# A change to a kernel

A Trainium2 kernel in Tile for eight cores. Each change is traced through the code before it is run; then its result is given, and at the end why.

## The reference

~~~python
import numpy as np
import jax
import jax.numpy as jnp
def _softmax(x, axis=-1):
    return jax.nn.softmax(x, axis=axis)
def _gelu(x):
    return jax.nn.gelu(x, approximate=True)
def _silu(x):
    return jax.nn.silu(x)
def _sigmoid(x):
    return jax.nn.sigmoid(x)
def _layernorm(x, axis=-1, eps=1e-05):
    m = jnp.mean(x, axis=axis, keepdims=True)
    v = jnp.var(x, axis=axis, keepdims=True)
    return (x - m) / jnp.sqrt(v + eps)
def _scatter_add(tgt, idx, src, axis=0):
    return tgt.at[idx].add(src)
def _segment_sum(src, seg, n):
    return jax.ops.segment_sum(src, seg, n)
kernel_name = 'mk_seq_preln_d1_jaxref_r2_58f5d5'
def setup_float32(seed: int=0):
    np.random.seed(seed)
    _w = jnp.asarray
    def _L0_attn_setup():
        import jax, jax.numpy as jnp
        import numpy as np
        import math
        HIDDEN = 1024
        NUM_HEADS = 16
        HEAD_DIM = HIDDEN // NUM_HEADS
        BATCH = 2
        SEQ = 2048
        BLOCK = 128
        TOPK = 64
        NEG = -1000000000.0
        def _split_heads(x):
            n, t, _ = x.shape
            return x.reshape(n, t, NUM_HEADS, HEAD_DIM).transpose(0, 2, 1, 3)
        def _local_attention(q, k, v):
            n, h, t, d = q.shape
            nb = t // BLOCK
            half = BLOCK // 2
            qb = q.reshape(n, h, nb, BLOCK, d)
            win = jnp.arange(nb)[:, None] * BLOCK - half + jnp.arange(2 * BLOCK)[None, :]
            valid = (win >= 0) & (win < t)
            winc = jnp.clip(win, 0, t - 1)
            kb = k[:, :, winc, :]
            vb = v[:, :, winc, :]
            scores = jnp.einsum('nhbqd,nhbkd->nhbqk', qb, kb) / math.sqrt(d)
            scores = jnp.where(valid[None, None, :, None, :], scores, NEG)
            probs = jax.nn.softmax(scores, axis=-1)
            ctx = jnp.einsum('nhbqk,nhbkd->nhbqd', probs, vb)
            return ctx.reshape(n, h, t, d)
        def _global_index(q):
            n, h, t, d = q.shape
            norm = jnp.linalg.norm(q, axis=-1)
            _, top_idx = jax.lax.top_k(norm, TOPK - 2)
            bos = jnp.zeros((n, h, 1), jnp.int32)
            eos = jnp.full((n, h, 1), t - 1, jnp.int32)
            return jnp.concatenate([bos, top_idx.astype(jnp.int32), eos], axis=-1)
        key = jax.random.key(0)
        ks = jax.random.split(key, 7)
        s = 1.0 / math.sqrt(HIDDEN)
        return {'hidden_states': jax.random.normal(ks[0], (BATCH, SEQ, HIDDEN), jnp.float32), 'Wq': jax.random.normal(ks[1], (HIDDEN, HIDDEN), jnp.float32) * s, 'bq': jnp.zeros((HIDDEN,), jnp.float32), 'Wk': jax.random.normal(ks[2], (HIDDEN, HIDDEN), jnp.float32) * s, 'bk': jnp.zeros((HIDDEN,), jnp.float32), 'Wv': jax.random.normal(ks[3], (HIDDEN, HIDDEN), jnp.float32) * s, 'bv': jnp.zeros((HIDDEN,), jnp.float32)}
    _L0_attn_in = _L0_attn_setup()
    def _L0_ffn_setup():
        import jax, jax.numpy as jnp
        import numpy as np
        key = jax.random.key(0)
        k1, k2, k3, k4 = jax.random.split(key, 4)
        B, S, D_IN, D_OUT = (4, 2048, 1024, 1024)
        x = jax.random.normal(k1, (B, S, D_IN), dtype=jnp.float32)
        weight = jax.random.normal(k2, (D_OUT, D_IN), dtype=jnp.float32) * 0.02
        scale_weight = jax.random.uniform(k3, (D_OUT,), dtype=jnp.float32, minval=0.5, maxval=1.5)
        bias = jax.random.normal(k4, (D_OUT,), dtype=jnp.float32) * 0.02
        return {'x': x, 'weight': weight, 'scale_weight': scale_weight, 'bias': bias}
    _L0_ffn_in = _L0_ffn_setup()
    _d = {'L0_attn_hidden_states': _L0_attn_in['hidden_states'], 'L0_attn_Wq': _L0_attn_in['Wq'], 'L0_attn_bq': _L0_attn_in['bq'], 'L0_attn_Wk': _L0_attn_in['Wk'], 'L0_attn_bk': _L0_attn_in['bk'], 'L0_attn_Wv': _L0_attn_in['Wv'], 'L0_attn_bv': _L0_attn_in['bv'], 'L0_ffn_weight': _L0_ffn_in['weight'], 'L0_ffn_scale_weight': _L0_ffn_in['scale_weight'], 'L0_ffn_bias': _L0_ffn_in['bias']}
    _x0 = _d['L0_attn_hidden_states']
    _d['L0_attn_hidden_states'] = jax.random.normal(jax.random.fold_in(jax.random.key(0), 1), (4, 1024, 1024), dtype=_x0.dtype)
    del _x0
    return _d
def reference_float32(L0_attn_hidden_states, L0_attn_Wq, L0_attn_bq, L0_attn_Wk, L0_attn_bk, L0_attn_Wv, L0_attn_bv, L0_ffn_weight, L0_ffn_scale_weight, L0_ffn_bias):
    def _L0_attn_ref(hidden_states, Wq, bq, Wk, bk, Wv, bv):
        import jax, jax.numpy as jnp
        import numpy as np
        import math
        HIDDEN = 1024
        NUM_HEADS = 16
        HEAD_DIM = HIDDEN // NUM_HEADS
        BATCH = 2
        SEQ = 2048
        BLOCK = 128
        TOPK = 64
        NEG = -1000000000.0
        def _split_heads(x):
            n, t, _ = x.shape
            return x.reshape(n, t, NUM_HEADS, HEAD_DIM).transpose(0, 2, 1, 3)
        def _local_attention(q, k, v):
            n, h, t, d = q.shape
            nb = t // BLOCK
            half = BLOCK // 2
            qb = q.reshape(n, h, nb, BLOCK, d)
            win = jnp.arange(nb)[:, None] * BLOCK - half + jnp.arange(2 * BLOCK)[None, :]
            valid = (win >= 0) & (win < t)
            winc = jnp.clip(win, 0, t - 1)
            kb = k[:, :, winc, :]
            vb = v[:, :, winc, :]
            scores = jnp.einsum('nhbqd,nhbkd->nhbqk', qb, kb) / math.sqrt(d)
            scores = jnp.where(valid[None, None, :, None, :], scores, NEG)
            probs = jax.nn.softmax(scores, axis=-1)
            ctx = jnp.einsum('nhbqk,nhbkd->nhbqd', probs, vb)
            return ctx.reshape(n, h, t, d)
        def _global_index(q):
            n, h, t, d = q.shape
            norm = jnp.linalg.norm(q, axis=-1)
            _, top_idx = jax.lax.top_k(norm, TOPK - 2)
            bos = jnp.zeros((n, h, 1), jnp.int32)
            eos = jnp.full((n, h, 1), t - 1, jnp.int32)
            return jnp.concatenate([bos, top_idx.astype(jnp.int32), eos], axis=-1)
        q = _split_heads(hidden_states @ Wq + bq)
        k = _split_heads(hidden_states @ Wk + bk)
        v = _split_heads(hidden_states @ Wv + bv)
        n, h, t, d = q.shape
        ctx = _local_attention(q, k, v)
        idx = _global_index(q)
        qg = jnp.take_along_axis(q, idx[..., None], axis=-2)
        g_scores = jnp.einsum('nhqd,nhkd->nhqk', qg, k) / math.sqrt(d)
        g_probs = jax.nn.softmax(g_scores, axis=-1)
        g_ctx = jnp.einsum('nhqk,nhkd->nhqd', g_probs, v)
        bn = jnp.arange(n)[:, None, None]
        bh = jnp.arange(h)[None, :, None]
        ctx = ctx.at[bn, bh, idx].set(g_ctx)
        out = ctx.transpose(0, 2, 1, 3).reshape(n, t, h * d)
        return out
    def _L0_ffn_ref(x, weight, scale_weight, bias):
        import jax, jax.numpy as jnp
        import numpy as np
        w = weight * scale_weight[:, None]
        out = jnp.einsum('bsi,oi->bso', x, w) + bias
        return out
    x = L0_attn_hidden_states
    x = x + _L0_attn_ref(_layernorm(x, axis=-1), L0_attn_Wq, L0_attn_bq, L0_attn_Wk, L0_attn_bk, L0_attn_Wv, L0_attn_bv)
    x = x + _L0_ffn_ref(_layernorm(x, axis=-1), L0_ffn_weight, L0_ffn_scale_weight, L0_ffn_bias)
    return x
_drawn_inputs = setup_float32
def setup_float32(seed=0):
    import zlib
    import numpy as np
    out = dict(_drawn_inputs(seed))
    spreads = {'L0_attn_bq': (0.0, 0.531), 'L0_attn_bk': (0.0, 0.8), 'L0_attn_bv': (0.0, 0.1)}
    factors = {'L0_ffn_bias': 3.761}
    for name, (base, spread) in spreads.items():
        noise = np.random.default_rng([zlib.crc32(name.encode()), seed]).standard_normal(out[name].shape)
        drawn = base * np.exp(spread * noise) if base else spread * noise
        out[name] = jnp.asarray(drawn.astype(out[name].dtype))
    for name, factor in factors.items():
        out[name] = (out[name] * factor).astype(out[name].dtype)
    return out
def setup_inputs():
    return {k: jnp.asarray(v).astype(jnp.bfloat16) for k, v in setup_float32(0).items()}
def reference(**inputs):
    out = reference_float32(**{k: v.astype(jnp.float32) for k, v in inputs.items()})
    return jax.tree.map(lambda v: v.astype(jnp.bfloat16), out)
~~~

## The kernel

This version passes the check below.

~~~python
import concourse.bass as bass
from concourse import mybir
from concourse.masks import make_identity
from concourse.libnrt import (
    PhysicalAddress,
    get_dma_mask_from_physical,
    logical_to_physical_core_id,
)
F32 = mybir.dt.float32
BF = mybir.dt.bfloat16
ALU = mybir.AluOpType
ACT = mybir.ActivationFunctionType
AX = mybir.AxisListType
GROUP = [list(range(8))]
HEADS = ("core_b", "hbm")
def input_shard_spec():
    return {
        "L0_attn_hidden_states": ("core_a", HEADS, None),
        "L0_attn_Wq": (None, HEADS),
        "L0_attn_Wk": (None, HEADS),
        "L0_attn_Wv": (None, HEADS),
        "L0_attn_bq": (HEADS,),
        "L0_attn_bk": (HEADS,),
        "L0_ffn_weight": (HEADS, None),
        "L0_ffn_scale_weight": (HEADS,),
    }
def kernel(tc, ins, outs):
    nc = tc.nc
    x = ins["L0_attn_hidden_states"]
    out = outs[0]
    P = 128
    with (
        tc.sbuf_pool(name="const", bufs=1) as cp,
        tc.sbuf_pool(name="work", bufs=1) as wp,
        tc.sbuf_pool(name="stream", bufs=3) as sp,
        tc.psum_pool(name="psum", bufs=2) as pp,
        tc.tile_pool(name="dram", bufs=1, space=bass.MemoryType.DRAM) as dp,
    ):
        def ps(tag, shape, dt, bufs):
            return pp.tile(shape, dt, name=tag, tag=tag, bufs=bufs)
        ident = cp.tile([P, P], BF, name="ident")
        make_identity(nc, ident[:])
        strip = cp.tile([P, 64], BF, name="strip")
        nc.vector.memset(strip[:], 0.0)
        for s in range(2):
            nc.vector.memset(strip[64 * s : 64 * s + 64, 31 + s : 32 + s], 1.0)
        pfx = cp.tile([32, 32], BF, name="pfx")
        forced = cp.tile([32, 256], F32, name="forced")
        iota1 = cp.tile([P, 64], BF, name="iota1")
        mhalf = cp.tile([P, 8], F32, name="mhalf")
        nc.vector.memset(mhalf[:], -0.5)
        warm = cp.tile([P, 8], F32, name="warm")
        nc.scalar.activation(warm[:], mhalf[:], ACT.Exp)
        W = {}
        for k in "qkv":
            W[k] = cp.tile([P, 8, 256], BF, name="w" + k)
        def load_w(k, eng=nc.sync):
            eng.dma_start(out=W[k][:], in_=ins["L0_attn_W" + k].rearrange("(a p) c -> p a c", p=P))
        xo = [[cp.tile([P, 1024], BF, name=f"xo{p}{t}") for t in range(2)] for p in range(2)]
        for p in range(2):
            for t in range(2):
                nc.sync.dma_start(out=xo[p][t][:], in_=x[p, t * P : (t + 1) * P, :])
        load_w("q")
        brow = cp.tile([P, 2, 2], BF, name="brow")
        with nc.allow_non_contiguous_dma(reason="small bias columns"):
            nc.sync.dma_start(out=brow[:, 0, :], in_=ins["L0_attn_bq"].rearrange("(m p) -> p m", p=P))
            nc.sync.dma_start(out=brow[:, 1, :], in_=ins["L0_attn_bk"].rearrange("(m p) -> p m", p=P))
        bcol = cp.tile([P, 2, 2], F32, name="bcol")
        bvb = sp.tile([P, 1024], BF, name="bvb", tag="bias", bufs=1)
        scl_b = cp.tile([P, 2], BF, name="scl_b")
        scl = cp.tile([P, 2], F32, name="scl")
        with nc.allow_non_contiguous_dma(reason="scale columns"):
            nc.sync.dma_start(out=scl_b[:], in_=ins["L0_ffn_scale_weight"].rearrange("(a p) -> p a", p=P))
        wn = sp.tile([P, 2, 1024], BF, name="wn", tag="t4", bufs=3)
        nc.sync.dma_start(out=wn[:], in_=ins["L0_ffn_weight"].rearrange("(t p) c -> p t c", p=P))
        def ln_stats(src):
            st = sp.tile([P, 2, 6], F32, name="st")
            for c in range(2):
                nc.vector.bn_stats(st[:, c, :], src[:, c * 512 : (c + 1) * 512])
            mv = sp.tile([P, 2], F32, name="mv")
            nc.vector.bn_aggr(mv[:], st[:])
            rs2 = sp.tile([P, 1], F32, name="rs2")
            nc.vector.tensor_scalar(mv[:, 1:2], mv[:, 1:2], 1e-5, None, op0=ALU.add)
            nc.gpsimd.tensor_tensor(rs2[:], mv[:, 1:2], mhalf[:, 0:1], op=ALU.pow)
            return mv, rs2
        def ln_apply(src, dst, st, eng=nc.vector):
            mv, rs2 = st
            eng.tensor_scalar(dst, src, mv[:, 0:1], rs2[:, 0:1], op0=ALU.subtract, op1=ALU.mult)
        def transpose8(src, dst3, eng):
            tp = ps("tp", [P, 8, P], BF, 2)
            for a in range(8):
                nc.tensor.transpose(tp[:, a, :], src[:, a * P : (a + 1) * P], ident[:])
            if eng == 2:
                nc.scalar.copy(dst3[:, 0:4], tp[:, 0:4])
                nc.vector.tensor_copy(dst3[:, 4:8], tp[:, 4:8])
            elif eng == 0:
                nc.vector.tensor_copy(dst3, tp[:])
            else:
                nc.scalar.copy(dst3, tp[:])
        QK = sp.tile([P, 8, 1024], BF, name="QK", tag="QK", bufs=1)
        KA1 = cp.tile([65, 4, 1024], BF, name="KA1")
        QAs = [[QK[0:65, 2 * m : 2 * m + 2, :] for m in range(2)],
               [W[k][0:65].rearrange("p a c -> p (a c)").rearrange("p (h q) -> p h q", h=2) for k in "qk"]]
        KAs = [QK[0:65, 4:8, :], KA1[:]]
        pts = [[cp.tile([P, 4, 2, P], BF, name=f"pt{t}{i}") for i in range(2)] for t in range(2)]
        VAs = [cp.tile([P, 8, 4, 65], BF, name=f"VA{i}") for i in range(2)]
        gblk = [cp.tile([P, P], BF, name=f"gblk{i}") for i in range(2)]
        def vkeys(j):
            return slice(j * P - 64, j * P + 64)
        def big(name):
            return sp.tile([P, 8, 1024], BF, name=name, tag="big", bufs=3)
        xnT = {}
        QT = [wp.tile([P, 2, 1024], BF, name=f"QT{i}") for i in range(2)]
        KT = [wp.tile([P, 2, 1024], BF, name=f"KT{i}") for i in range(2)]
        ul = {}
        q2s = [None, None]
        nmx = [wp.tile([P, 4, 8], BF, name=f"nmx{i}") for i in range(2)]
        def group(arm):
            root = arm.logical - arm.logical % 4
            return arm.logical % 4, [logical_to_physical_core_id(root + d) for d in range(4)]
        def ports(src, dst):
            return get_dma_mask_from_physical(src, dst)
        def spread(jobs, ns):
            for arm in tc.SwitchCoreId([mybir.EngineType.Pool], n=128):
                r, peers = group(arm)
                me = int(arm) % 128
                pas = [PhysicalAddress.from_phys(q) for q in peers]
                waits = []
                for sem, dst, pieces, acquire in jobs:
                    srcs = [pieces(d) for d in range(4)]
                    if srcs[0] is srcs[1]:
                        mask = ports(me, me)
                        for q in peers:
                            mask &= ports(me, q)
                        ts = [bass.RemoteDMATransfer(
                            dma_engine_mask=mask, src=srcs[0],
                            dsts=[bass.Dst(dst(r), rid=pa.rid, pnc=pa.pnc, write_sem=sem.sem) for pa in pas])]
                        inc = 4 * bin(mask).count("1")
                    else:
                        ts = []
                        inc = 0
                        for d in range(4):
                            ts.append(bass.RemoteDMATransfer(
                                dma_engine_mask=ports(me, peers[d]) & (0x1111 << d), src=srcs[d],
                                dst=bass.Dst(dst(r), rid=pas[d].rid, pnc=pas[d].pnc, write_sem=sem.sem)))
                            inc += bin(ports(peers[d], me) & (0x1111 << r)).count("1")
                    tcc.remote_dma_fused(ts)
                    waits.append((sem, inc, acquire))
                for sem, inc, acquire in waits:
                    tcc.wait_inc(sem, inc, acquire=acquire if isinstance(acquire, list) else [acquire],
                                 expected_ns=ns)
        def keep_warm(src, n):
            acc = ps("sc", [P, 512], F32, 2)
            for _ in range(n):
                nc.tensor.matmul(acc[:], ident[:], src, start=True, stop=True)
        xns = {}
        def own_stats(p, t):
            xns[p, t] = ln_stats(xo[p][t][:])
        def own_apply(p, t):
            xn = sp.tile([P, 1024], BF, name="xn", tag="xn", bufs=2)
            ln_apply(xo[p][t][:], xn[:], xns[p, t])
            xns[p, t] = xn
        def share_x(p):
            jobs = []
            for t in range(2):
                stg = sp.tile([P, 8, P], BF, name="stg", tag="stg", bufs=3)
                transpose8(xns[p, t][:], stg[:], 1 - t)
                jobs.append((xsem[2 * p + t], lambda r, t=t: xnT[p, t][:, r, :, :], lambda d, v=stg[:]: v, xnT[p, t][:]))
            spread(jobs, 7000)
        def scale_w():
            nc.scalar.copy(scl[:], scl_b[:])
            for t in range(2):
                nc.scalar.activation(wn[:, t, :], wn[:, t, :], ACT.Copy, scale=scl[:, t : t + 1])
        def share_w():
            jobs = []
            for t in range(2):
                stg = sp.tile([P, 8, P], BF, name="stg", tag="stg", bufs=3)
                transpose8(wn[:, t, :], stg[:], 1)
                jobs.append((wsem[t], lambda r, t=t: wTd[r // 2][:, 2 * (r % 2) + t, :, :], lambda d, v=stg[:]: v,
                             [wTd[0][:], wTd[1][:]]))
            spread(jobs, 8000)
        def proj(p, k, bi, dst):
            for o in range(4):
                t, m = (o % 2, o // 2) if k == "k" else (o // 2, o % 2)
                if True:
                    acc = ps("mm", [P, 512], F32, 2)
                    accv = acc[:].rearrange("p (r q) -> p r q", q=P)
                    for a in range(8):
                        nc.tensor.matmul(accv, W[k][:, a, m * P : (m + 1) * P], xnT[p, t][:, :, a, :],
                                         start=a == 0, stop=a == 7)
                        if k == "k" and p and a % 2 and a < 7:
                            yield
                    tv = dst[:, m, :].rearrange("p (r u q) -> p u r q", u=2, q=P)[:, t]
                    nc.scalar.activation(tv, accv, ACT.Identity, bias=bcol[:, bi, m : m + 1])
                    if k == "q":
                        qv = q2s[p][:, m, :].rearrange("p (r u q) -> p u r q", u=2, q=P)[:, t]
                        nc.scalar.activation(qv, accv, ACT.Square, bias=bcol[:, bi, m : m + 1])
                    yield
        def alloc_q2(p):
            q2s[p] = sp.tile([P, 2, 1024], BF, name="q2", tag="t4", bufs=3)
        def do_q(p):
            return proj(p, "q", 0, QT[p])
        def qa(p, m):
            for s in range(2):
                nc.sync.dma_start(out=QAs[p][m][0:64, s, :], in_=QT[p][64 * s : 64 * s + 64, m, :])
        def do_k(p):
            return proj(p, "k", 1, KT[p])
        def ka(p, m):
            for s in range(2):
                nc.sync.dma_start(out=KAs[p][0:64, 2 * m + s, :], in_=KT[p][64 * s : 64 * s + 64, m, :])
        def do_v(p):
            for j in range(8):
                acc = ps("tp" if (p, j) == (1, 6) else "mm", [P, 512], F32, 2)
                for a in range(8):
                    for s in range(2):
                        blk = (7 * s if j == 0 else j - 1 + s)
                        lo = 64 * s if j == 0 else 64 - 64 * s
                        nc.tensor.matmul(acc[64 * s : 64 * s + 64, 0:256], xnT[p, blk % 2][:, blk // 2, a, lo : lo + 64],
                                         W["v"][:, a, :], start=a == 0, stop=a == 7)
                nc.scalar.copy(VAs[p][:, j, :, 0:64], acc[:, 0:256].rearrange("p (h d) -> p h d", d=64))
                yield
        def pass1(p, ms=(0, 1)):
            for m in ms:
                for i in range(4):
                    accs = [ps("sc", [P, 512], F32, 2), ps("gs", [P, 512], F32, 2)]
                    for bb in range(2):
                        b = 2 * i + bb
                        for s in range(2):
                            q = QT[p][64 * s : 64 * s + 64, m, b * P : (b + 1) * P]
                            o = accs[s][:, bb * 256 : (bb + 1) * 256]
                            kk = KT[p][64 * s : 64 * s + 64, m, :]
                            if b == 0:
                                nc.tensor.matmul(o[:, 64:256], q, kk[:, 0:192], start=True, stop=True)
                                nc.tensor.matmul(o[:, 0:64], q, kk[:, 0:64], start=True, stop=True)
                            elif b == 7:
                                nc.tensor.matmul(o[:, 0:192], q, kk[:, 832:1024], start=True, stop=True)
                                nc.tensor.matmul(o[:, 192:256], q, kk[:, 960:1024], start=True, stop=True)
                            else:
                                nc.tensor.matmul(o, q, kk[:, b * P - 64 : b * P + 192], start=True, stop=True)
                    for s in range(2):
                        nc.vector.tensor_reduce(nmx[p][:, 2 * m + s, 2 * i : 2 * i + 2],
                                                accs[s][:].rearrange("p (b k) -> p b k", k=256),
                                                axis=AX.X, op=ALU.max, negate=True)
                    yield
                maxrow(p, m)
        def maxrow(p, m):
            tpm = ps("tp", [P, 8, P], BF, 2)
            nc.tensor.transpose(tpm[0:16, 0, :], nmx[p][:, 2 * m : 2 * m + 2, :].rearrange("p h b -> p (h b)"),
                                ident[:])
            nmT = sp.tile([16, P], BF, name="nmT", bufs=2)
            nc.vector.tensor_copy(nmT[:], tpm[0:16, 0, :])
            nmTs[p, m] = nmT
        nmTs = {}
        def put_max(p, m):
            nc.sync.dma_start(out=QAs[p][m][64:65, :, :].rearrange("o h (b q) -> o (h b) q", q=P),
                              in_=nmTs[p, m][:])
        def pass2(p, h, t):
            VA = VAs[p]
            QA, KA = QAs[p][h // 2], KAs[p]
            pt = pts[t][h % 2]
            for i in range(2):
                acc = ps("sc", [P, 512], F32, 2)
                for c in range(4):
                    b = 4 * i + 2 * (c // 2) + t
                    j = b + c % 2
                    o = acc[:, c * P : (c + 1) * P]
                    q = QA[:, h % 2, b * P : (b + 1) * P]
                    ks = min(max(j * P - 64, 0), 896)
                    nc.tensor.matmul(o, KA[:, h, ks : ks + P], q, start=True, stop=True)
                pv2 = pt[:].rearrange("p a k q -> p (a k q)")[:, i * 512 : (i + 1) * 512]
                if i == t:
                    e = slice(0, P) if t == 0 else slice(3 * P, 4 * P)
                    f = slice(P, 4 * P) if t == 0 else slice(0, 3 * P)
                    hp = slice(64 * t, 64 * t + 64)
                    nc.scalar.activation(pv2[hp, e], acc[hp, e], ACT.Exp, scale=0.125)
                    nc.scalar.activation(pv2[:, f], acc[:, f], ACT.Exp, scale=0.125)
                else:
                    nc.scalar.activation(pv2, acc[:], ACT.Exp, scale=0.125)
            yield
            pvb = ps("mm", [P, 512], F32, 2)
            pv = pvb[:, 0:260].rearrange("p (b d) -> p b d", d=65)
            for r in range(4):
                b = 2 * r + t
                for c in range(2):
                    j = (b + c) % 8
                    nc.tensor.matmul(pv[:, r, :], pt[:, r, c, :], VA[:, j, h, :], start=c == 0, stop=c == 1)
            if p not in ul:
                ul[p] = sp.tile([P, 8, 256], BF, name=f"ul{p}", tag="ul", bufs=1)
            rv = sp.tile([P, 4, 1], F32, name="rv")
            nc.vector.reciprocal(rv[:], pv[:, :, 64:65])
            nc.vector.tensor_tensor(rv[:], rv[:], byt(nmk[:, p, :, h], t), op=ALU.mult)
            nc.vector.tensor_tensor(byt(ul[p][:], t)[:, :, h * 64 : h * 64 + 64], pv[:, :, 0:64],
                                    rv[:].to_broadcast([P, 4, 64]), op=ALU.mult)
            yield
        def byt(v, t):
            return v.rearrange("p (r u) c -> p r u c", u=2)[:, :, t]
        def norms():
            n2 = wp.tile([32, 256], F32, name="n2")
            acc = ps("mm", [P, 512], F32, 2)
            k = 0
            for p in range(2):
                for m in range(2):
                    for c in range(4):
                        o = 8 * c + 4 * p + 2 * m
                        nc.tensor.matmul(acc[0:32, 0:256], strip[:, 31 - o : 63 - o],
                                         q2s[p][:, m, c * 256 : (c + 1) * 256], start=k == 0, stop=k == 15)
                        k += 1
            nc.scalar.copy(n2[:], acc[0:32, 0:256])
            return n2
        idf = cp.tile([64, 64], F32, name="idf")
        rkT = wp.tile([P, 2, 8, 4, 1], BF, name="rkT")
        nmk = wp.tile([P, 2, 8, 4, 1], F32, name="nmk")
        def topk(n2):
            nw = [wp.tile([32, 256], F32, name=f"nw{i}") for i in range(2)]
            def rounds(src, dst):
                for r in range(8):
                    nc.vector.max(dst[:, r * 8 : r * 8 + 8], src[:])
                    if r < 7:
                        nc.vector.match_replace(nw[r % 2][:], dst[:, r * 8 : r * 8 + 8], src[:], -1.0)
                        src = nw[r % 2]
                    yield
            c64 = wp.tile([32, 64], F32, name="c64")
            yield from rounds(n2, c64)
            tc1 = ps("gs", [P, 512], F32, 2)
            nc.tensor.transpose(tc1[0:64, 0:32], c64[:], idf[0:32, 0:32])
            cT = wp.tile([64, 4, 4, 8], F32, name="cT")
            nc.vector.tensor_copy(cT[:], tc1[0:64, 0:32].rearrange("k (c r) -> k c r", r=8).unsqueeze(2)
                                  .to_broadcast([64, 4, 4, 8]))
            tc2 = ps("gs", [P, 512], F32, 2)
            cand = tc2[0:32, 0:256]
            for c in range(4):
                nc.tensor.transpose(cand[:, 64 * c : 64 * c + 64],
                                    cT[:, c].rearrange("k q r -> k (q r)"), idf[:])
            yield
            m8 = wp.tile([32, 64], F32, name="m8")
            yield from rounds(cand, m8)
            mask = nw[0]
            nc.vector.scalar_tensor_tensor(mask[:], n2[:], m8[:, 61:62], forced[:], op0=ALU.is_ge, op1=ALU.max)
            rank = nw[1]
            nc.vector.tensor_tensor_scan(rank[:], mask[:], mask[:], 0.0, op0=ALU.add, op1=ALU.max)
            cnt = wp.tile([32, 1], BF, name="cnt")
            nc.vector.tensor_copy(cnt[:], rank[:, 255:256])
            acc = ps("gs", [P, 512], F32, 2)
            nc.tensor.matmul(acc[0:32, 0:1], pfx[:], cnt[:], start=True, stop=True)
            off = wp.tile([32, 1], F32, name="off")
            nc.vector.tensor_copy(off[:], acc[0:32, 0:1])
            nc.vector.scalar_tensor_tensor(rank[:], rank[:], off[:, 0:1], mask[:], op0=ALU.add, op1=ALU.mult)
            rk = wp.tile([32, 256], BF, name="rk")
            nc.vector.scalar_tensor_tensor(rk[:], rank[:], 64.0, rank[:], op0=ALU.is_le, op1=ALU.mult)
            tpr = ps("tp", [P, 8, P], BF, 2)
            for f in range(2):
                nc.tensor.transpose(tpr[:, f, 0:32], rk[:, f * P : (f + 1) * P], ident[0:32, 0:32])
            for p in range(2):
                nc.vector.tensor_copy(rkT[:, p, :, :, 0].rearrange("q (c f) h -> q f c h", f=2),
                                      tpr[:, 0:2, 0:32].rearrange("q f (c u h) -> q u f c h", u=2, h=4)[:, p])
            nc.vector.tensor_scalar(nmk[:], rkT[:], 0.0, None, op0=ALU.is_equal)
            yield
        Ss = {}
        def onehot(p, m, eng):
            hs = slice(2 * m, 2 * m + 2)
            if p not in Ss:
                Ss[p] = sp.tile([P, 8, 4, 64], BF, name=f"S{p}", tag="S", bufs=1)
            eng.tensor_tensor(Ss[p][:, :, hs], rkT[:, p, :, hs].to_broadcast([P, 8, 2, 64]),
                              iota1[:].unsqueeze(1).unsqueeze(1).to_broadcast([P, 8, 2, 64]), op=ALU.is_equal)
        STs = {}
        def qtok(p, m):
            tpq = ps("tp", [P, 8, P], BF, 2)
            for b in range(8):
                nc.tensor.transpose(tpq[:, b, :], QT[p][:, m, b * P : (b + 1) * P], ident[:])
            Qk = sp.tile([P, 8, P], BF, name="Qk", bufs=4)
            nc.scalar.copy(Qk[:], tpq[:])
            Qks[p, m] = Qk
            yield
        Qks = {}
        def late(i):
            if not lates:
                lates.append(sp.tile([P, 8, 1024], BF, name="late", tag="QK", bufs=1))
            return lates[0][:, i, :]
        lates = []
        fbbs = []
        def s_t(p, S, m):
            tps = ps("tp", [P, 8, P], BF, 2)
            for b in range(8):
                nc.tensor.transpose(tps[:, b, :], S[:, b, 2 * m : 2 * m + 2, :].rearrange("p h g -> p (h g)"),
                                    ident[:])
            if p:
                ST = late(6 + m).rearrange("p (a q) -> p a q", q=P)
            else:
                ST = sp.tile([P, 8, P], BF, name="ST", bufs=2)[:]
            nc.scalar.copy(ST, tps[:])
            return ST
        def global_a(p, m):
            S = Ss[p]
            Qk = Qks[p, m]
            qg = ps("mm", [P, 512], F32, 2)
            for b in range(8):
                nc.tensor.matmul(qg[:, 0:128], Qk[:, b, :],
                                 S[:, b, 2 * m : 2 * m + 2, :].rearrange("p h g -> p (h g)"),
                                 start=b == 0, stop=b == 7)
            QgT = sp.tile([P, 64], BF, name="QgT", bufs=2)
            for s in range(2):
                nc.vector.tensor_copy(QgT[64 * s : 64 * s + 64, :], qg[64 * s : 64 * s + 64, 64 * s : 64 * s + 64])
            yield
            ST = s_t(p, S, m)
            yield
            gm = sp.tile([P, 2], F32, name="gm", bufs=2)
            accs = []
            for n in range(2):
                acc = ps("gs", [P, 512], F32, 2)
                accs.append(acc)
                for s in range(2):
                    hp = slice(64 * s, 64 * s + 64)
                    nc.tensor.matmul(acc[hp, :], QgT[hp, :], KT[p][hp, m, n * 512 : (n + 1) * 512],
                                     start=True, stop=True)
                nc.vector.tensor_reduce(gm[:, n : n + 1], acc[:], axis=AX.X, op=ALU.max)
            gn = sp.tile([P, 1], F32, name="gn", bufs=2)
            nc.vector.tensor_scalar(gn[:], gm[:, 0:1], gm[:, 1:2], -0.125, op0=ALU.max, op1=ALU.mult)
            yield
            Pg = sp.tile([P, 1024], BF, name="Pg", bufs=2)
            gs = sp.tile([P, 2], F32, name="gs", bufs=2)
            for n in range(2):
                nc.scalar.activation(Pg[:, n * 512 : (n + 1) * 512], accs[n][:], ACT.Exp, bias=gn[:, 0:1],
                                     scale=0.125, accum_out=gs[:, n : n + 1])
            yield
            tpg = ps("tp", [P, 8, P], BF, 2)
            for j in range(8):
                if j == 0:
                    for s in range(2):
                        nc.tensor.transpose(tpg[64 * s : 64 * s + 64, 0, :], Pg[:, 960 * s : 960 * s + 64], ident[:])
                else:
                    nc.tensor.transpose(tpg[:, j, :], Pg[:, vkeys(j)], ident[:])
            PgT = sp.tile([P, 8, P], BF, name="PgT", bufs=2)
            nc.scalar.copy(PgT[:], tpg[:])
            gt = sp.tile([P, 1], F32, name="gt", bufs=2)
            nc.vector.tensor_tensor(gt[:], gs[:, 0:1], gs[:, 1:2], op=ALU.add)
            gr = sp.tile([P, 1], F32, name="gr", bufs=2)
            nc.vector.reciprocal(gr[:], gt[:])
            yield
            gc = ps("mm", [P, 512], F32, 2)
            for j in range(8):
                nc.tensor.matmul(gc[:, 0:128].rearrange("p (h d) -> p h d", d=64), PgT[:, j, :],
                                 VAs[p][:, j, 2 * m : 2 * m + 2, 0:64], start=j == 0, stop=j == 7)
            gb2 = gblk2[p][m]
            for s in range(2):
                hp = slice(64 * s, 64 * s + 64)
                nc.vector.tensor_scalar(gb2[hp, hp], gc[hp, hp], gr[hp, :], None, op0=ALU.mult)
            STs[p, m] = (ST, gb2)
            yield
        gblk2 = [gblk, [cp.tile([P, P], BF, name=f"gblkb{i}") for i in range(2)]]
        xbv = xo
        def addb():
            for p in range(2):
                for t in range(2):
                    nc.gpsimd.tensor_tensor(xbv[p][t][:], xo[p][t][:], bvb[:], op=ALU.add)
                    yield
        def combine(p, t):
            snd = sp.tile([P, 4, 256], BF, name="snd", tag="stg", bufs=3)
            for m in range(2):
                ST, gb2 = STs[p, m]
                sc = ps("mm", [P, 512], F32, 2)
                for r in range(4):
                    nc.tensor.matmul(sc[:, r * P : (r + 1) * P], ST[:, 2 * r + t, :], gb2[:], start=True, stop=True)
                nc.vector.tensor_tensor(snd[:, :, m * P : (m + 1) * P], sc[:].rearrange("p (b f) -> p b f", f=P),
                                        byt(ul[p][:], t)[:, :, m * P : (m + 1) * P], op=ALU.add)
                yield
            spread([(csem[2 * p + t], lambda r: rcv[p][t][:, r, :], lambda d: snd[:, d, :], rcv[p][t][:])], 4000)
        wT = []
        def prep_w():
            for i in range(2):
                wT.append(sp.tile([P, 4, 8, P], BF, name=f"wT{i}", tag="xnT", bufs=4))
                nc.sync.dma_start(out=wT[i][:], in_=wTd[i][:])
        def ffn_in(p, j):
            x1t = late(0) if j else sp.tile([P, 1024], BF, name="x1t", bufs=1)[:]
            eng = nc.vector if p and j else nc.gpsimd
            eng.tensor_tensor(x1t, rcv[p][j][:].rearrange("p r f -> p (r f)"), xbv[p][j][:], op=ALU.add)
            yield
            st = ln_stats(x1t)
            yield
            xn2 = sp.tile([P, 1024], BF, name="xn2", tag="xn", bufs=2)
            if p or j:
                ln_apply(x1t, xn2[:], st)
            else:
                mv, rs2 = st
                nb = sp.tile([P, 1], F32, name="nb")
                nc.vector.tensor_scalar(nb[:], mv[:, 0:1], rs2[:, 0:1], -1.0, op0=ALU.mult, op1=ALU.mult)
                nc.scalar.activation(xn2[:], x1t, ACT.Identity, bias=nb[:, 0:1], scale=rs2[:, 0:1])
            ffst[p, j] = [xn2]
            yield
            x1b = sp.tile([P, 1024], F32, name="x1b", tag="t4", bufs=3)
            nc.gpsimd.tensor_tensor(x1b[:], x1t, fbbs[0][:], op=ALU.add)
            ffst[p, j].append(x1b)
            yield
        ffst = {}
        obs = {}
        NEAR = (4, 5, 6, 7)
        def ffn_tile(p, j):
            xn2 = ffst[p, j][0]
            x2T = late(2 + j).rearrange("p (a q) -> p a q", q=P)
            transpose8(xn2[:], x2T, 1 + p)
            yield
            ob = late(4 + j).rearrange("p (h c) -> p h c", c=512)
            obs[p, j] = ob
            for hf in range(2):
                acc = ps("mm" if (p, j, hf) == (0, 1, 0) else "gs", [P, 512], F32, 2)
                hs = slice(hf * 512, (hf + 1) * 512)
                for a in range(8):
                    nc.tensor.matmul(acc[:].rearrange("p (o q) -> p o q", q=P), x2T[:, a, :], wT[hf][:, :, a, :],
                                     start=a == 0, stop=a == 7)
                    if a % 2 and a < 7:
                        yield
                nc.vector.tensor_tensor(ob[:, hf, :], acc[:], ffst[p, j][1][:, hs], op=ALU.add)
                yield
        def send(p, j, hf, part=(1, 0)):
            hs = slice(hf * 512, (hf + 1) * 512)
            k = 4 * p + 2 * j + hf
            engs = [mybir.EngineType.Pool, mybir.EngineType.SP] + ([mybir.EngineType.Activation] if p else [])
            for arm in tc.SwitchCoreId(engs, n=128):
                r = arm.logical % 8
                root = arm.logical - r
                dst = logical_to_physical_core_id(root)
                if r and 1 in part:
                    pa = PhysicalAddress.from_phys(dst)
                    tcc.remote_dma(land[k][:, r - 1, :] if k in NEAR else land[k][r], obs[p, j][:, hf, :], remote_sem=osem[k], pid=pa.pnc,
                                   routing_id=pa.rid, dma_engine_mask=ports(int(arm) % 128, dst))
                elif not r and 0 in part:
                    inc = sum(bin(ports(logical_to_physical_core_id(root + o), dst)).count("1") for o in range(1, 8))
                    (nc.scalar if p else nc.sync).dma_start(out=out[p][j * P : (j + 1) * P, hs], in_=obs[p, j][:, hf, :])
                    tcc.wait_inc(osem[k], inc, acquire=[land[k][:]])
                    for g in range(2):
                        o = out[2 * g + p].rearrange("(r u q) c -> u r q c", r=4, u=2)[j]
                        lo = 1 - g
                        if k in NEAR:
                            nc.sync.dma_start(out=o[lo:, :, hs].rearrange("r q c -> q r c"),
                                              in_=land[k][:, 4 * g + lo - 1 : 4 * g + 3, :])
                        else:
                            nc.sync.dma_start(out=o[lo:, :, hs], in_=land[k][4 * g + lo : 4 * g + 4])
        def sends(p, j):
            for hf in range(2):
                send(p, j, hf)
        def run(*gens):
            gens = [iter(g) for g in gens]
            while gens:
                for g in list(gens):
                    if next(g, END) is END:
                        gens.remove(g)
        def chain(*gens):
            for g in gens:
                yield from g
        def call(f, *a):
            f(*a)
            yield
        def idle(n):
            for _ in range(n):
                yield
        END = object()
        def step(order):
            for o in order:
                if isinstance(o, tuple):
                    send(*o)
                else:
                    next(o, END)
        def late_loads():
            nc.sync.dma_start(out=bvb[:], in_=ins["L0_attn_bv"][:].partition_broadcast(P))
        wTd = [dp.tile([P, 4, 8, P], BF, name=f"wTd{i}") for i in range(2)]
        rcv = [[wp.tile([P, 4, 256], BF, name=f"rcv{p}{m}") for m in range(2)] for p in range(2)]
        land = [wp.tile([P, 7, 512], BF, name=f"land{k}") if k in NEAR else dp.tile([8, P, 512], BF, name=f"land{k}")
                for k in range(8)]
        for p in range(2):
            for t in range(2):
                xnT[p, t] = sp.tile([P, 4, 8, P], BF, name=f"xnT{p}{t}", tag="xnT", bufs=4)
        def setup():
            nc.vector.tensor_copy(idf[:], ident[0:64, 0:64])
            nc.vector.memset(pfx[:], 0.0)
            for c in (8, 16, 24):
                nc.vector.tensor_tensor(pfx[:, c:32], pfx[:, c:32], ident[0:32, 0 : 32 - c], op=ALU.add)
            nc.vector.memset(forced[:], 0.0)
            nc.vector.memset(forced[:, 255:256], 1.0)
            nc.vector.memset(forced[0:24, 255:256], 0.0)
            nc.vector.memset(forced[0:8, 0:1], 1.0)
            nc.gpsimd.iota(iota1[:], pattern=[[1, 64]], base=1, channel_multiplier=0,
                           allow_small_or_imprecise_dtypes=True)
            nc.vector.tensor_copy(bcol[:], brow[:])
            for p in range(2):
                nc.gpsimd.memset(KAs[p][64:65, :, :], 1.0)
            for i in range(2):
                nc.gpsimd.memset(pts[0][i][64:128, 0, 0, :], 0.0)
                nc.gpsimd.memset(pts[1][i][0:64, 3, 1, :], 0.0)
            for t in VAs:
                nc.gpsimd.memset(t[:, :, :, 64:65], 1.0)
            for t in gblk:
                nc.gpsimd.memset(t[:], 0.0)
            for t in gblk2[1]:
                nc.gpsimd.memset(t[:], 0.0)
        with (
            tc.manual_schedule(engines={mybir.EngineType.Pool, mybir.EngineType.SP}),
            tc.collective(replica_groups=GROUP, shared_outs=[t[:] for t in (*xnT.values(), *rcv[0], *rcv[1], *land, *wTd)], sems=18,
                          alternate_barrier_sems=True) as tcc,
        ):
            xsem, csem, osem = tcc.sems[0:4], tcc.sems[4:8], tcc.sems[8:16]
            wsem = tcc.sems[16:18]
            alloc_q2(0)
            alloc_q2(1)
            with tc.manual_schedule(engines={mybir.EngineType.DVE, mybir.EngineType.PE, mybir.EngineType.Activation}):
                own_stats(0, 0)
                own_stats(0, 1)
                own_apply(0, 0)
                own_apply(0, 1)
                share_x(0)
                keep_warm(xo[0][0][:, 0:512], 8)
                own_stats(1, 0)
                own_stats(1, 1)
                own_apply(1, 0)
                own_apply(1, 1)
                scale_w()
                share_x(1)
                setup()
                q0 = do_q(0)
                next(q0)
                load_w("k", nc.scalar)
                load_w("v", nc.scalar)
                run(q0)
                share_w()
                for m in range(2):
                    qa(0, m)
                run(do_q(1))
            late_loads()
            run(addb())
            n2 = norms()
            with tc.manual_schedule(engines={mybir.EngineType.DVE}):
                tk = topk(n2)
                for _ in range(9):
                    next(tk)
                k0, k1, v0 = do_k(0), do_k(1), do_v(0)
                next(k0)
                next(k0)
                next(tk)
                run(k0)
                for m in range(2):
                    ka(0, m)
                for _ in range(8):
                    next(tk)
                    next(v0)
                run(qtok(0, 0))
                run(v0)
                run(tk)
            with tc.manual_schedule(engines={mybir.EngineType.DVE, mybir.EngineType.PE, mybir.EngineType.Activation}):
                prep_w()
                pa, pb, kq = pass1(0, (0,)), pass1(0, (1,)), k1
                oh = {(p, m): call(onehot, p, m, nc.vector) for p in range(2) for m in range(2)}
                pm = {(p, m): call(put_max, p, m) for p in range(2) for m in range(2)}
                qt = {(p, m): qtok(p, m) for p in range(2) for m in range(2)}
                u = {(t, h): pass2(0, h, t) for t in range(2) for h in range(4)}
                a0, a1, a2, a3 = (u[0, h] for h in range(4))
                b0, b1, b2, b3 = (u[1, h] for h in range(4))
                g0, g1 = global_a(0, 0), global_a(0, 1)
                c0, c1 = combine(0, 0), combine(0, 1)
                def late_ka():
                    for m in range(2):
                        ka(1, m)
                        qa(1, m)
                    fbbs.append(sp.tile([P, 1024], BF, name="fbb", tag="bias", bufs=1))
                    nc.sync.dma_start(out=fbbs[0][:], in_=ins["L0_ffn_bias"][:].partition_broadcast(P))
                v = do_v(1)
                step([pa, kq, kq, pa, kq, kq, qt[0, 1], pa, kq, kq, pa, kq, kq, pa, pm[0, 0], oh[0, 0], pb, kq, g0, g0, pb, kq,
                      g0, oh[0, 1], kq, kq, g0, a0, g1, g1, pb, kq, kq, g0, pb, kq, kq, g1, g1, v, pb, pm[0, 1], call(late_ka),
                      a1, g1, a0, g0, v, a2, a1, g1, a3, v, a2, b0, a3, c0, c0, c0])
                pa, pb = pass1(1, (0,)), pass1(1, (1,))
                ffi = {(p, t): ffn_in(p, t) for p in range(2) for t in range(2)}
                fft = {(p, t): ffn_tile(p, t) for p in range(2) for t in range(2)}
                e, f, y, k = (fft[p, t] for p in range(2) for t in range(2))
                h0, h1, i0, i1 = (ffi[p, t] for p in range(2) for t in range(2))
                g0, g1 = global_a(1, 0), global_a(1, 1)
                step([oh[1, 0], h0, qt[1, 0], pa, v, b1, g0, b0, pa, v, qt[1, 1], b1, pa, v, b2, h0, pa, b2, b3, g0, g0, g0,
                      v, b3, c1, c1, c1, h0, pa, pm[1, 0], oh[1, 1], pb, v, e, h0, h1, g1, pb, e, e, g0])
                a0, a1, a2, a3 = (pass2(1, h, 0) for h in range(4))
                b0, b1, b2, b3 = (pass2(1, h, 1) for h in range(4))
                d0, d1 = combine(1, 0), combine(1, 1)
                step([pb, e, e, (0, 0, 0, [1]), a0, g1, pb, h1, a1, e, e, h1, h1, a0, pb, pm[1, 1], g0, e, e, (0, 0, 1, [1]),
                      (0, 0, 0, [0]), (0, 0, 1, [0]), f, g1, f, f, a1, g1, a2, g1, f, f, (0, 1, 0), a3, g1, a2, a3, b0,
                      d0, d0, b1, d0, b0, b2, b1, b3, b2, i0, b3, d1, d1, d1,
                      i0, f, f, i0, f, f, i0, (0, 1, 1), i1, y, y, y, i1, y, y, (1, 0, 0), i1, y, y, i1, k, y, y, (1, 0, 1),
                      k, k, k, k, (1, 1, 0), k, k, k, k, (1, 1, 1), k])
~~~

## The check

Each version is built for the chip and then run in the instruction-level simulator with its race detector on. The run must end, and the outputs must be finite and agree with the reference within bounds. A version can fail by a data race, a semaphore race, a deadlock, NaN or inf, wrong values, a read of memory that it has not written, or a refusal by the build. The simulator fills memory that was never written with NaN and refuses most reads of bytes that still belong to an earlier tile. Tile gives a tile its slot at its first write; tiles of one tag take their slots in the order in which the code first writes them, while other ready work may be reordered; a deadlock over slots is found when the kernel is built.

## Change 1, to the kernel above

~~~diff
--- before.py
+++ after.py
@@ -663,7 +663,7 @@
                 v = do_v(1)
                 step([pa, kq, kq, pa, kq, kq, qt[0, 1], pa, kq, kq, pa, kq, kq, pa, pm[0, 0], oh[0, 0], pb, kq, g0, g0, pb, kq,
                       g0, oh[0, 1], kq, kq, g0, a0, g1, g1, pb, kq, kq, g0, pb, kq, kq, g1, g1, v, pb, pm[0, 1], call(late_ka),
-                      a1, g1, a0, g0, v, a2, a1, g1, a3, v, a2, b0, a3, c0, c0, c0])
+                      a1, g1, a2, a0, g0, a1, g1, v, a3, a2, v, a3, b0, c0, c0, c0])
                 pa, pb = pass1(1, (0,)), pass1(1, (1,))
                 ffi = {(p, t): ffn_in(p, t) for p in range(2) for t in range(2)}
                 fft = {(p, t): ffn_tile(p, t) for p in range(2) for t in range(2)}
~~~

### Trace

1. The diff has one hunk, the tail of the first `step([...])` list. Old: `a1, g1, a0, g0, v, a2, a1, g1, a3, v, a2, b0, a3, c0, c0, c0`. New: `a1, g1, a2, a0, g0, a1, g1, v, a3, a2, v, a3, b0, c0, c0, c0`. The counts per generator are unchanged: a1 twice, a0 once, a2 twice, a3 twice, b0 once, v twice, g0 once, g1 twice, c0 three times. Only interleaving moves. Buffers concerned: `pts`, `ul[0]`, PSUM tags `sc`, `mm` and `tp`, and the small `rv` tiles. No shape, semaphore or index changes.

2. What each trip of `pass2(p, h, t)` does. The first `next` computes scores into two `sc` tiles and writes exponentials into `pt = pts[t][h % 2]`. The second runs `nc.tensor.matmul(pv[:, r, :], pt[:, r, c, :], VA[:, j, h, :], ...)`, then the normalisation into `ul[p]`. Thus `pt` is live between the two trips of one generator. `a0..a3` are `u[0, h]`, so t = 0: a0 and a2 share `pts[0][0]`, a1 and a3 share `pts[0][1]`, and b0 has `pts[1][0]`.

3. Does each pair still finish before its tile is reused? The earlier line `g0, oh[0, 1], kq, kq, g0, a0, g1, g1, ...` gives a0 its first trip. Old tail: a1(1), a0(2), a2(1), a1(2), a3(1), a2(2), a3(2); a0(2) precedes a2(1) and a1(2) precedes a3(1). New tail: a1(1), a2(1), a0(2), a1(2), a3(1), a2(2), a3(2). For `pts[0][1]`: a1(2) precedes a3(1), so that tile is sound. For `pts[0][0]`: a2(1) now precedes a0(2).

4. Could slot rotation give a2 a separate buffer? `pts` is built as `[[cp.tile([P, 4, 2, P], BF, name=f"pt{t}{i}") for i in range(2)] for t in range(2)]`, once, in pool `const` with distinct names. `pt = pts[t][h % 2]` picks an existing tile, so no new tile is requested and nothing rotates. Both generators address the same bytes.

5. Following the values. a0(1) writes exp of head 0 into `pt00`. a2(1) then writes exp of head 2 into the same ranges: for i = 0 = t, `pv2[hp, e]` with partitions 0 to 63 and columns 0 to 127, then columns 128 to 511 on all partitions; for i = 1, all of columns 512 to 1023. Every element of head 0 is replaced, the zeroed block from `setup` excepted, which stays zero for both. a0(2) multiplies these by `VA[:, j, 0, :]`: head 2 weights on head 0 values. The first trip r = 0 covers block 0, a middle trip r = 2 block 4, the last r = 3 block 6. a2(2) later reads the same intact tile and gets head 2 right.

6. Is it a race instead? All accesses go through one tile, and dependencies follow traced order: a0(2) follows a2(1)'s ACT writes as an ordinary read after write, and a3 never touches that tile. The two sets of exponentials are also ordered, as a write after a write of that tile, by Tile's dependencies in traced order. The order is definite, with the wrong content.

7. Finite or not? The 65th column of `VA` is 1.0, so `pv[:, :, 64:65]` is the positive sum of head 2's weights, and `reciprocal` is well defined. The result is a true weighted average of head 0's V rows with another head's weights, hence finite.

8. Other inputs of the earlier a2(1): `QAs[0][1]` rows 0 to 63 come from `qa(0, m)` earlier, row 64 from `pm[0, 1]`, which stands before `call(late_ka)` and so before the tail; `KAs[0]` from `ka(0, m)`. All are written in time.

9. Deadlock or slots: each `sc` pair is drained by its own exponentials in the same trip, and each `mm` tile within its trip. `g0` reaches its sixth trip and `g1` its fifth and sixth before c0, so `STs[0, 0]` and `STs[0, 1]` exist; a3(2) also precedes c0, so `ul[0]` is complete for t = 0. The last `v` trips use their tiles and release them. No cycle appears.

10. Size of the error. `combine` adds `ul[0]` into `snd`, except that top-k rows were zeroed by `nmk`. On every core, one head of four for half the blocks of the first batch is wrong. With score spread near 1.4 over about 256 keys, the averages carry roughly 0.2 of noise per element, and two unrelated weightings differ by about that, against outputs of order one. The FFN's layernorm spreads some of it further.

11. Weighing: steps 3 to 5 give a certain overwrite on every schedule; nothing else fails earlier. The only doubt is the width of the unstated bounds. Forecast: the run ends, finite, with wrong attention values for head 0 of each core.

Verdict before the run: it gives wrong values (chance of passing: 4 in 100).

### Result

The version gave wrong values.

~~~text
AssertionError: relative error 3.390047e-02 > 2e-2
assert 0.03390046504588387 < 0.02
~~~

## Trying a fix

Steps 3 to 5 of the trace found this fault. The relative error 3.390047e-02 against the bound 2e-2 is the overwritten `pts[0][0]`, head 0 weighted by head 2. The repair puts `a0`'s second trip before `a2`'s first.

~~~diff
--- before.py
+++ after.py
@@ -664,5 +664,5 @@
                 step([pa, kq, kq, pa, kq, kq, qt[0, 1], pa, kq, kq, pa, kq, kq, pa, pm[0, 0], oh[0, 0], pb, kq, g0, g0, pb, kq,
                       g0, oh[0, 1], kq, kq, g0, a0, g1, g1, pb, kq, kq, g0, pb, kq, kq, g1, g1, v, pb, pm[0, 1], call(late_ka),
-                      a1, g1, a2, a0, g0, a1, g1, v, a3, a2, v, a3, b0, c0, c0, c0])
+                      a1, g1, a0, a2, g0, a1, g1, v, a3, a2, v, a3, b0, c0, c0, c0])
                 pa, pb = pass1(1, (0,)), pass1(1, (1,))
                 ffi = {(p, t): ffn_in(p, t) for p in range(2) for t in range(2)}
~~~

With `a0, a2`, head 0's matmuls read `pts[0][0]` before head 2's exponentials replace it, and the write waits for that read. `a1` already ends before `a3` begins. Trip counts stay the same, `sc` and `mm` tiles are drained within their trips, and `g0`, `g1` and `a3` finish before `c0`. The remaining risk is a second fault hidden by the wrong values, or a slot cycle in the new interleaving; neither shows in the code. Chance of passing: 95 in 100.

The patched version passed the check.

The run confirms that restoring the order of `a0` and `a2` brings the error within the bound; the patched version was not run on a chip. The patch cures the fault and keeps the rest of the new interleaving. It gives up the part of the change that started `a2` before `a0`'s second trip. Keeping that part would need a separate `pts` tile for head 2, with its block zeroed in `setup`, and room for it.

## Why change 1 failed

The deciding rule is in the code: one tile per `(t, h % 2)`, made once and live across a `yield`, must be read by its first user before the next generator writes it. Tile keeps conflicting accesses to a tile in the order traced, so a wrong traced order is carried out faithfully. Before the change, `a0`'s second trip stood ahead of `a2`'s first. A chip would be harmed too: the instruction stream itself computes the wrong product (not run).

The trace in hindsight. The forecast was right. Steps 3 to 5 decided it, and they hold. Step 9's counts agree on a recount: `g0` and `g1` each reach a sixth trip before `c0`. Step 10 rested on an estimate ("roughly 0.2 of noise per element") and step 11 on bounds that are not printed; the result settles that doubt. The trace named no second fault, and the patched version showed none.

To carry over. When the steps of interleaved generators are reordered, list each tile that several generators share and that stays live across a `yield`, and check that its reader's trip still comes before any other generator's trip that overwrites the bytes it reads.
